# A change to a kernel

A Trainium2 kernel in Tile for eight cores. Each change is traced through the code before it is run; then its result is given, and at the end why.

## The inputs

From the reference program:

~~~python
kernel_name = 'mk_adj_resnorm_d2_adj_r2_ea862b'
~~~

The reference program's inputs, by name, type and shape, before any split over the cores:

~~~text
x: bfloat16 [4096, 256]
adj: bfloat16 [4096, 4096]
L0_gnn_W1: bfloat16 [256, 256]
L0_gnn_b1: bfloat16 [256]
L0_gnn_asrc1: bfloat16 [256]
L0_gnn_adst1: bfloat16 [256]
L0_gnn_W2: bfloat16 [256, 256]
L0_gnn_b2: bfloat16 [256]
L0_gnn_asrc2: bfloat16 [256]
L0_gnn_adst2: bfloat16 [256]
L1_gnn_wq0: bfloat16 [256, 256]
L1_gnn_bq0: bfloat16 [256]
L1_gnn_wk0: bfloat16 [256, 256]
L1_gnn_bk0: bfloat16 [256]
L1_gnn_wv0: bfloat16 [256, 256]
L1_gnn_bv0: bfloat16 [256]
L1_gnn_wres: bfloat16 [256, 256]
L1_gnn_bres: bfloat16 [256]
L1_gnn_wq1: bfloat16 [256, 256]
L1_gnn_bq1: bfloat16 [256]
L1_gnn_wk1: bfloat16 [256, 256]
L1_gnn_bk1: bfloat16 [256]
L1_gnn_wv1: bfloat16 [256, 256]
L1_gnn_bv1: bfloat16 [256]
~~~

## The kernel

This version passes the check below. Parts that the changes do not touch are left out, as marked.

~~~python
# ... lines 1 to 4 stand in the diff
BF = mybir.dt.bfloat16
F32 = mybir.dt.float32
ALU = mybir.AluOpType
ACTF = mybir.ActivationFunctionType
# ... lines 9 to 14 stand in the diff
    return {"adj": (("core_a", "core_b", "hbm"), None)}
def kernel(tc, ins, outs):
    with ExitStack() as es:
        _body(tc, tc.nc, ins, outs[0], es)
def _weave(fg, bg, per):
    bg = iter(bg)
    for _ in fg:
        for _ in range(per):
            f = next(bg, None)
            if f is not None:
                f()
    for f in bg:
        f()
def _body(tc, nc, ins, out, es):
    V, S, G, T = nc.vector, nc.scalar, nc.gpsimd, nc.tensor
    keep = es.enter_context(tc.sbuf_pool(name="keep", bufs=1))
    work = es.enter_context(tc.sbuf_pool(name="work", bufs=2))
    ps_big = es.enter_context(tc.psum_pool(name="ps_big", bufs=4))
    ps_tp = es.enter_context(tc.psum_pool(name="ps_tp", bufs=2))
    ps_mi = es.enter_context(tc.psum_pool(name="ps_mi", bufs=2))
    def K(shape, dt, name):
        return keep.tile(shape, dt, name=name)
    def tp_tile():
        return ps_tp.tile([128, 1024], BF, name="tp")
    def mi_tile():
        return ps_mi.tile([128, 512], F32, name="mi")
    def big_tile():
        return ps_big.tile([128, 512], F32, name="big")
    adjT = K([128, 4, 8, 512], BF, "adjT")
    h1a = [K([128, 8, XW], BF, f"h1a{r}") for r in range(4)]
    ident = K([128, 128], BF, "ident")
    ones = K([128, 128], BF, "ones")
    xown = K([128, 4, 256], BF, "xown")
    h0s = K([128, 4, XW], BF, "h0s")
    x1f = K([128, 4, 256], F32, "x1f")
    h1s = K([128, 4, XW], BF, "h1s")
    x1Ts = K([128, 4, 2, 128], BF, "x1Ts")
    epsc = K([128, 4], F32, "epsc")
    V.memset(epsc[:], -0.5)
    eps5 = K([128, 1], F32, "eps5")
    V.memset(eps5[:], 1e-5)
    eroot = K([128, 1], F32, "eroot")
    pid = nc.sync.partition_id()
    busy = adjT[:, 3, 7, :]
    V.memset(busy, 0.0)
    def warm(ps, n, N=512):
        for _ in range(n):
            T.matmul(ps[:, 0:N], busy[:, 0:128], busy[:, 0:N], start=True, stop=True)
    idle = big_tile()
    warm(idle, 7)
    G.memset(ident[:], 0.0)
    G.affine_select(out=ident[:], in_=ident[:], compare_op=ALU.not_equal, fill=1.0, base=0,
                    pattern=[[-1, 128]], channel_multiplier=1)
    G.memset(ones[:], 1.0)
    g_mask = ExitStack()
    gat = g_mask.enter_context(tc.sbuf_pool(name="gat", bufs=1))
    g_x = ExitStack()
    gx = g_x.enter_context(tc.sbuf_pool(name="gx", bufs=1))
    g_st = ExitStack()
    wst = es.enter_context(tc.sbuf_pool(name="wst", bufs=1, side="right"))
    early = g_st.enter_context(tc.sbuf_pool(name="early", bufs=1, side="right"))
    stage = g_st.enter_context(tc.sbuf_pool(name="stage", bufs=4, side="right"))
# ... lines 77 to 93 stand in the diff
        d = nc.sync.dma_start(out=st[:],
                              in_=ins["adj"].rearrange("(r p) j -> p r j", p=128)[:, :, R * 512:(R + 1) * 512])
        if after is not None:
            tc.add_manual_dep(d.ins, after.ins.name,
                              mybir.DependencyInfo(mybir.DependencyClass.Sync, mybir.DependencyReason.DATA),
                              reason="the row exchange goes first on the DMA rings")
        stages.append(st)
    load_adj(0)
    adiag = early.tile([128, 4, 128], BF, name="adiag")
    load_adj(1)
    W2s, b2s = [], []
    def load_rest(after):
# ... lines 106 to 116 stand in the diff
    wres = wst.tile([128, 2, 256], BF, name="w_wres")
    bqc = [K([128, 2], BF, f"c_bq{i}") for i in range(2)]
    brow = K([128, 3, 256], BF, "brow")
    G.memset(brow[:], 0.0)
    def load_attention_weights():
        for i in range(2):
            for t, w in ((wq, "wq"), (wk, "wk"), (wv, "wv")):
                nc.sync.dma_start(out=t[i][:], in_=ins[f"L1_gnn_{w}{i}"].rearrange("(c p) d -> p c d", p=128))
            nc.sync.dma_start(out=bqc[i][:], in_=ins[f"L1_gnn_bq{i}"].rearrange("(c p) -> p c", p=128),
                              allow_slow_non_contiguous=True)
# ... lines 127 to 165 stand in the diff
        tp = tp_tile()
        for c in range(2):
            T.transpose(tp[:, c * 128:(c + 1) * 128], src[:, c * 128:(c + 1) * 128], ident[:])
        return tp[:, 0:256].rearrange("p (c r) -> p c r", c=2)
    def ecopy(eng, out, in_):
        if eng is S:
            S.copy(out=out, in_=in_)
        else:
            eng.tensor_copy(out=out, in_=in_)
    def gather(cc, sem, dst, src):
        i32 = mybir.dt.int32
        inc = cc.remote_dma_broadcast_einops(dst.bitcast(i32), src.bitcast(i32), remote_sem=sem,
                                             repeat="R p f -> S p R f")
        cc.wait_inc(sem, inc, acquire=[dst])
    def flatT(t):
        return t.rearrange("p c i -> p (c i)")
    cc_stack = ExitStack()
# ... lines 183 to 192 stand in the diff
        for c in range(2):
            for k in range(2):
# ... lines 195 to 201 stand in the diff
        for k in range(2):
            r = rr * 2 + k
            for rt in range(4):
                T.transpose(tp[:, k, rt * 128:(rt + 1) * 128], stages[R][:, rt, r * 128:(r + 1) * 128], ident[:])
        ecopy(eng, adjT[:, rr * 2:rr * 2 + 2, R, :], tp)
    def mask_block(b):
        R, rr = b // 2, b % 2
        V.tensor_scalar(out=mask[:, rr * 2:rr * 2 + 2, R, :], in0=adjT[:, rr * 2:rr * 2 + 2, R, :], scalar1=0.0,
                        scalar2=None, op0=ALU.not_equal)
    g_order = ExitStack()
# ... lines 212 to 235 stand in the diff
        for r in range(4):
            junk = work.tile([128, 256], F32, name="y4", bufs=5)
            V.scalar_tensor_tensor(out=junk[:, 0:128], in0=adiag[:, r, :], scalar=1.0, in1=ident[:], op0=ALU.mult,
# ... lines 239 to 251 stand in the diff
        for r in range(4):
            S.activation(out=Dg[:, r, :], in_=ident[:], func=ACTF.Copy, scale=ug[:, 0, r:r + 1])
        yield
# ... lines 255 to 266 stand in the diff
        ok = K([128, 1], BF, "gok" + tag)
        V.tensor_scalar(out=ok[:], in0=m[:], scalar1=SAFE, scalar2=None, op0=ALU.is_le)
        yield
        ps = mi_tile()
        T.matmul(ps[:, 0:1], ones[:], ok[:], start=True, stop=True)
        yield
        bad = K([128, 1], mybir.dt.int32, "gbad" + tag)
        S.activation(out=bad[:], in_=ps[:, 0:1], func=ACTF.Copy, scale=-1.0, bias=128.0)
        yield bad
    def true_max_gat(Z, sc, hl, x_own, x_of, lateP):
        a = work.tile([128, 512], F32, name="El", bufs=1)
        sd = work.tile([128, 3, 4], F32, name="slow_s", bufs=1)
        nm = work.tile([128, 3, 4], F32, name="slow_m", bufs=1)
        V.tensor_copy(out=sd[:, 0, :], in_=sc[:, :, 1])
        V.tensor_scalar(out=sd[:, 1, :], in0=sc[:, :, 1], scalar1=0.2, scalar2=None, op0=ALU.mult)
# ... lines 282 to 288 stand in the diff
                    for q in range(2):
                        dg = work.tile([128, 128], BF, name="slow_d", bufs=2)
# ... lines 291 to 296 stand in the diff
                                           op1=ALU.max)
                    tp = tp_tile()
                    for r in range(4):
                        m = work.tile([128, 128], BF, name="slow_d", bufs=2)
# ... lines 301 to 315 stand in the diff
            V.memset(P[:], 0.0)
        for rt in range(4):
            Zr = Z[rt][:, 0:257]
            if rt >= 2 and lateP:
                T.matmul(Zr, ident[:], x_own[:, rt, 0:257], start=False, stop=True)
            dg = work.tile([128, 128], BF, name="slow_d", bufs=2)
# ... lines 322 to 328 stand in the diff
                T.transpose(tp[:, r * 128:(r + 1) * 128], P[:, r * 128:(r + 1) * 128], ident[:])
            PT = work.tile([128, 8, 128], BF, name="PT", bufs=3)
# ... lines 331 to 354 stand in the diff
            T.matmul(Z[rt][:, 0:257], P[:, rt * 128:(rt + 1) * 128], x, start=first, stop=last)
    def z_tiles():
        return [big_tile() for _ in range(4)]
# ... lines 358 to 365 stand in the diff
            first, last = n == mms[0], n == mms[-1]
            edge_mm(Z, P, (2, 3) if n < halves else range(4) if n < late_from else (0, 1), x, first, last)
# ... lines 368 to 410 stand in the diff
    bads = {}
    def set_bad(check, tag):
        bads[tag] = next(check)
    def load_bad(tag):
# ... lines 415 to 433 stand in the diff
    hooks[18].append(lambda: next(diag1))
    hooks[20].append(lambda: next(diag1))
    hooks[24].append(lambda: z_self(Z, Dg1[0], h0s))
    check1 = guard(gmx1[:], "1")
    hooks[18].append(lambda: next(check1))
# ... lines 439 to 445 stand in the diff
        if n < LATE1:
            return defer1.tile([128, 512], BF, name="Pm")
# ... lines 448 to 455 stand in the diff
        hb = work.tile([128, 8], BF, name="slow_b", bufs=1)
        hl = [work.tile([128, 4, 8], F32, name=f"slow_h{q}", bufs=1) for q in range(2)]
        for r in range(4):
            V.tensor_copy(out=hb[:], in_=src(r))
            V.tensor_copy(out=hl[0][:, r, :], in_=hb[:])
            V.tensor_tensor(out=hl[1][:, r, :], in0=src(r), in1=hl[0][:, r, :], op=ALU.subtract)
        return hl
    with tc.If(bads["1"]):
        true_max_gat(Z, sc1, split_scores(lambda r: scores_of(h0a[r])[:, :, 0]), h0s,
# ... lines 465 to 473 stand in the diff
        hs = [work.tile([128, 256], BF, name="Zn4", bufs=4) for _ in range(4)]
        late = iter(late)
        def pick(n):
            for _ in range(n):
                f = next(late, None)
                if f is not None:
                    f()
        def norms(a):
            for r in (a, a + 1):
                V.reciprocal(out=rl[:, r:r + 1], in_=Z[r][:, 256:257])
            S.activation(out=hs[a][:], in_=Z[a][:, 0:256], func=ACTF.Relu, scale=rl[:, a:a + 1])
            V.tensor_scalar(out=hs[a + 1][:], in0=Z[a + 1][:, 0:256], scalar1=rl[:, a + 1:a + 2], scalar2=0.0,
                            op0=ALU.mult, op1=ALU.max)
        norms(0)
        pick(3)
        ecopy(V, h1T[:, 0], tpose(hs[0]))
        ecopy(S, h1T[:, 1], tpose(hs[1]))
        send_h1(0)
        for f in late:
# ... lines 493 to 507 stand in the diff
        tp = tp_tile()
        for ci in range(2):
            for co in range(2):
                T.transpose(tp[:, (ci * 2 + co) * 128:(ci * 2 + co + 1) * 128], w[:, co, ci * 128:(ci + 1) * 128], ident[:])
        S.copy(out=dst, in_=tp[:, 0:512].rearrange("p (c o) -> p c o", c=2))
    def prep(i):
        At = K([128, 2, 256], BF, f"A{i}")
        A.append(At)
        for c in range(2):
            ps = mi_tile()
            for o in range(2):
                T.matmul(ps[:, 0:256], wq[i][:, o, c * 128:(c + 1) * 128], wk[i][:, o, :], start=(o == 0),
                         stop=(o == 1))
            S.mul(out=At[:, c, :], in_=ps[:, 0:256], mul=1.0 / 16.0)
            yield
        q = K([128, 2], F32, f"qb{i}")
        qb.append(q)
        ps = mi_tile()
        for c in range(2):
            for o in range(2):
                T.matmul(ps[:, c:c + 1], wk[i][:, o, c * 128:(c + 1) * 128], bqc[i][:, o:o + 1], start=(o == 0),
                         stop=(o == 1))
        S.mul(out=q[:], in_=ps[:, 0:2], mul=1.0 / 16.0)
        yield
        n = 512 if i == 0 else 256
        b = K([128, n], F32, f"bvb{i}")
        ps = mi_tile()
        T.matmul(ps[:, 0:n], ones[:], brow[:].rearrange("p k d -> p (k d)")[:, i * 512:i * 512 + n], start=True, stop=True)
        S.copy(out=b[:], in_=ps[:, 0:n])
        bvb.append(b)
        yield
        transposed_w(wv[i], wvT[i][:, :, 0:256])
        yield
        if i == 0:
            transposed_w(wres, wvT[0][:, :, 256:512])
            yield
    g_order = ExitStack()
    g_order.enter_context(tc.manual_schedule())
    steps, steps1 = prep(0), prep(1)
    epilogue1(late1)
    x1a = x1Ta = None
    def next_exchange():
        nonlocal cc, sems, x1a, x1Ta
        cc_stack.close()
        g_st.close()
        x1p = es.enter_context(tc.sbuf_pool(name="x1p", bufs=1, side="right", reuse_waits="tile"))
        x1a = [x1p.tile([128, 8, 256], BF, name=f"x1a{r}") for r in range(4)]
        x1Ta = [x1p.tile([128, 8, 2, 128], BF, name=f"x1Ta{r}") for r in range(4)]
        cc = cc_stack.enter_context(tc.collective(
            replica_groups=GROUPS, sems=8, shared_outs=[t[:] for t in x1a + x1Ta]))
        sems = list(cc.sems)
    g_x.close()
    g_d2 = ExitStack()
    defer2 = g_d2.enter_context(tc.sbuf_pool(name="defer2", bufs=19, reuse_waits="tile"))
# ... lines 562 to 568 stand in the diff
    diag2 = gat_diag(sc2, "2")
    hooks[7].append(lambda: Dg2.append(next(diag2)))
    hooks[9].append(lambda: next(diag2))
    hooks[12].append(lambda: next(diag2))
    hooks[17].append(lambda: z_self(Z2, Dg2[0], h1s))
    for t in range(8, 22, 2):
        hooks[t].append(lambda: next(steps, None))
    hooks[28].append(next_exchange)
    check2 = guard(gmx2[:], "2")
    hooks[20].append(lambda: key_max(gmx2, h1a))
    hooks[24].append(lambda: next(check2))
# ... lines 580 to 588 stand in the diff
    with tc.If(bads["2"]):
        true_max_gat(Z2, sc2, split_scores(lambda r: scores_of(h1a[r])[:, :, 0]), h1s,
                     lambda r, R: h1a[r][:, bass.ds(R, 1), 0:257].rearrange("p a d -> p (a d)"), lateP2)
    def rstd(rs, mv, k):
        V.tensor_scalar(out=rs[:, 0, k:k + 1], in0=mv, scalar1=1e-5, scalar2=None, op0=ALU.add)
        G.tensor_tensor(out=rs[:, 1, k:k + 1], in0=rs[:, 0, k:k + 1], in1=epsc[:, 0:1], op=ALU.pow)
    def make_q(i, xTr, q, eng=None):
        ps = mi_tile()
        for o in range(2):
            for c in range(2):
                T.matmul(ps[:, o * 128:(o + 1) * 128], A[i][:, c, o * 128:(o + 1) * 128], xTr[:, c, :],
                         start=(c == 0), stop=(c == 1))
        for o in range(2):
            if eng is S:
                S.activation(out=q[:, o, :], in_=ps[:, o * 128:(o + 1) * 128], func=ACTF.Identity, bias=qb[i][:, o:o + 1])
            else:
                V.tensor_scalar(out=q[:, o, :], in0=ps[:, o * 128:(o + 1) * 128], scalar1=qb[i][:, o:o + 1],
                                scalar2=None, op0=ALU.add)
    def mean_rstd(y, mv, k):
        st = work.tile([128, 6], F32, name="bst", bufs=4)
        V.bn_stats(out=st[:], in_=y)
        V.bn_aggr(out=mv[:, k, :], in_=st[:])
    g_order = ExitStack()
    g_order.enter_context(tc.manual_schedule())
    qT0 = K([128, 4, 2, 128], BF, "qT0")
    res = K([128, 4, 256], F32, "res")
    v1s = h1s
    x2Ts = x1Ts
    def e2_rows(b):
        rl = work.tile([128, 4], F32, name="rl", bufs=2)
        mv = work.tile([128, 4, 2], F32, name="bmv")
        rs = work.tile([128, 2, 4], F32, name="brs")
        ys = [work.tile([128, 256], F32, name="y4", bufs=5) for _ in range(2)]
        for k in range(2):
            V.reciprocal(out=rl[:, k:k + 1], in_=Z2[b * 2 + k][:, 256:257])
            S.activation(out=ys[k][:], in_=Z2[b * 2 + k][:, 0:256], func=ACTF.Relu, scale=rl[:, k:k + 1])
        yield
        for k in range(2):
            V.tensor_tensor(out=ys[k][:], in0=ys[k][:], in1=xown[:, b * 2 + k, :], op=ALU.add)
            mean_rstd(ys[k][:], mv, k)
            rstd(rs, mv[:, k, 1:2], k)
        yield
        xs = []
        for k in range(2):
            x = work.tile([128, 256], BF, name="Zn4", bufs=4)
            V.tensor_scalar(out=x[:], in0=ys[k][:], scalar1=mv[:, k, 0:1], scalar2=rs[:, 1, k:k + 1], op0=ALU.subtract,
                            op1=ALU.mult)
            xs.append(x)
        yield
        for k in range(2):
            r = b * 2 + k
            ecopy(V, x1Ts[:, r], tpose(xs[k]))
            gather(cc, sems[r], x1Ta[r].rearrange("p R c i -> p R (c i)"), flatT(x1Ts[:, r]))
        yield
        for k in range(2):
            r = b * 2 + k
            make_q(0, x1Ts[:, r], qT0[:, r], S)
            yield
        for k in range(2):
            r = b * 2 + k
            ps = mi_tile()
            for c in range(2):
                T.matmul(ps[:, 0:256], x1Ts[:, r, c, :], wvT[0][:, c, 0:256], start=(c == 0), stop=(c == 1))
            V.tensor_tensor(out=v1s[:, r, 0:256], in0=ps[:, 0:256], in1=bvb[0][:, 0:256], op=ALU.add)
            gather(cc, sems[4 + r], x1a[r][:], v1s[:, r, 0:256])
            yield
        for k in range(2):
            G.tensor_scalar(out=x1f[:, b * 2 + k, :], in0=ys[k][:], scalar1=mv[:, k, 0:1], scalar2=rs[:, 1, k:k + 1],
                            op0=ALU.subtract, op1=ALU.mult)
        yield
    def residual(r):
        ps = mi_tile()
        T.matmul(ps[:, 0:256], ones[:], brow[:, 1, :], start=True, stop=False)
        for c in range(2):
            T.matmul(ps[:, 0:256], x1Ts[:, r, c, :], wvT[0][:, c, 256:512], start=False, stop=(c == 1))
        S.copy(out=res[:, r, :], in_=ps[:, 0:256])
    e01, e23 = e2_rows(0), e2_rows(1)
    def run(gen, n):
        for _ in range(n):
            next(gen, None)
    run(e01, 3)
    for f in late2:
# ... lines 671 to 677 left out
    x2a = [t[:, :, 0:256] for t in h1a]
    x2Ta = [att.tile([128, 8, 2, 128], BF, name=f"x2Ta{r}") for r in range(4)]
    x2f = att.tile([128, 4, 256], F32, name="x2f")
    qT1, outs_s, v2s = h1T, xown, h0s
    def switch_exchange(n, tiles):
        nonlocal cc, sems
        cc_stack.close()
        cc = cc_stack.enter_context(tc.collective(replica_groups=GROUPS, sems=n, shared_outs=[t[:] for t in tiles]))
        sems = list(cc.sems)
    LAYERS = ((qT0, x1Ta, x1a), (qT1, x2Ta, x2a))
    Ps, stats, Zps = {}, {}, {}
    def scores(i, rt, r):
        qT, xT, _ = LAYERS[i]
        if (i, rt) not in Ps:
            Ps[i, rt] = att.tile([128, 4, 1024], BF, name="P", bufs=4)
            stats[i, rt] = work.tile([128, 2, 8], F32, name="stat", bufs=4)
        P, st = Ps[i, rt], stats[i, rt]
        tiles = []
        for h in range(2):
            ps = big_tile()
            for c in range(2):
                T.matmul(ps[:], qT[:, rt, c, :], xT[r][:, h * 4:(h + 1) * 4, c, :], start=(c == 0), stop=(c == 1))
            tiles.append(ps)
        yield
        for h, ps in enumerate(tiles):
            k = r * 2 + h
            V.tensor_reduce(out=st[:, 0, k:k + 1], in_=ps[:], axis=AX.X, op=ALU.max, negate=True)
            S.activation(out=P[:, r, h * 512:(h + 1) * 512], in_=ps[:], func=ACTF.Exp, bias=st[:, 0, k:k + 1], scale=1.0,
                         accum_out=st[:, 1, k:k + 1])
    nms = {}
    def row_max(i, rt):
        st = stats[i, rt]
        nm = nms[i, rt] = work.tile([128, 12], F32, name="nm", bufs=4)
        V.tensor_reduce(out=nm[:, 0:1], in_=st[:, 0, :], axis=AX.X, op=ALU.min)
        S.activation(out=nm[:, 1:9], in_=st[:, 0, :], func=ACTF.Exp, bias=nm[:, 0:1], scale=-1.0)
    def normalise(i, rt):
        P, st, nm = Ps[i, rt], stats[i, rt], nms[i, rt]
        junk = work.tile([128, 8], F32, name="junk4")
        V.scalar_tensor_tensor(out=junk[:], in0=nm[:, 1:9], scalar=1.0, in1=st[:, 1, :], op0=ALU.mult, op1=ALU.mult,
                               accum_out=nm[:, 9:10])
        V.reciprocal(out=nm[:, 10:11], in_=nm[:, 9:10])
        f = work.tile([128, 8], F32, name="fac", bufs=4)
        V.tensor_scalar(out=f[:], in0=nm[:, 1:9], scalar1=nm[:, 10:11], scalar2=None, op0=ALU.mult)
        for k in range(8):
            Ph = P[:, k // 2, (k % 2) * 512:(k % 2 + 1) * 512]
            if k < ((4, 2, 2, 2), (4, 3, 3, 4))[i][rt]:
                V.tensor_scalar(out=Ph, in0=Ph, scalar1=f[:, k:k + 1], scalar2=None, op0=ALU.mult)
            else:
                G.tensor_scalar(out=Ph, in0=Ph, scalar1=f[:, k:k + 1], scalar2=1.0, op0=ALU.mult, op1=ALU.mult)
    PTs = {}
    def turn(i, rt, r):
        tp = tp_tile()
        for R in range(8):
            T.transpose(tp[:, R * 128:(R + 1) * 128], Ps[i, rt][:, r, R * 128:(R + 1) * 128], ident[:])
        PT = work.tile([128, 8, 128], BF, name="PT", bufs=3)
        V.tensor_tensor(out=PT[:], in0=tp.rearrange("p (R i) -> p R i", R=8),
                        in1=adjT[:, r, :, rt * 128:(rt + 1) * 128], op=ALU.add)
        PTs[i, rt, r] = PT
    def mix(i, rt, r):
        xa = LAYERS[i][2]
        if r == 0:
            Zps[i, rt] = mi_tile()
        PT = PTs.pop((i, rt, r))
        for R in range(8):
            T.matmul(Zps[i, rt][:, 0:256], PT[:, R, :], xa[r][:, R, 0:256], start=(r == 0 and R == 0),
                     stop=(r == 3 and R == 7))
    def finish0(rt):
        Zp = Zps.pop((0, rt))
        V.scalar_tensor_tensor(out=x2f[:, rt, :], in0=Zp[:, 0:256], scalar=0.0, in1=res[:, rt, :], op0=ALU.max,
                               op1=ALU.add)
        x = work.tile([128, 256], BF, name="Zn4", bufs=4)
        S.copy(out=x[:], in_=x2f[:, rt, :])
        yield
        ecopy(V, x2Ts[:, rt], tpose(x))
        gather(cc, sems[rt], x2Ta[rt].rearrange("p R c i -> p R (c i)"), flatT(x2Ts[:, rt]))
        yield
        make_q(1, x2Ts[:, rt], qT1[:, rt])
        yield
        ps = mi_tile()
        for c in range(2):
            T.matmul(ps[:, 0:256], x2Ts[:, rt, c, :], wvT[1][:, c, :], start=(c == 0), stop=(c == 1))
        V.tensor_tensor(out=v2s[:, rt, 0:256], in0=ps[:, 0:256], in1=bvb[1][:], op=ALU.add)
        gather(cc, sems[4 + rt], x2a[rt], v2s[:, rt, 0:256])
        G.tensor_tensor(out=x2f[:, rt, :], in0=x2f[:, rt, :], in1=x1f[:, rt, :], op=ALU.add)
        yield
    def finish1(rt):
        Zp = Zps.pop((1, rt))
        x3 = work.tile([128, 256], F32, name="y4", bufs=5)
        V.scalar_tensor_tensor(out=x3[:], in0=Zp[:, 0:256], scalar=0.0, in1=x2f[:, rt, :], op0=ALU.max, op1=ALU.add)
# ... lines 767 to 769 left out
        S.activation(out=rs[:, 0, 0:1], in_=mv[:, 0, 1:2], func=ACTF.Sqrt, bias=eps5[:])
        V.reciprocal(out=rs[:, 1, 0:1], in_=rs[:, 0, 0:1])
        yield
        V.tensor_scalar(out=outs_s[:, rt, :], in0=x3[:], scalar1=mv[:, 0, 0:1], scalar2=rs[:, 1, 0:1],
                        op0=ALU.subtract, op1=ALU.mult)
        parts = ((0, 128),) if rt < 3 else ((0, 64), (64, 128))
        for k, (a, b) in enumerate(parts):
            gather(cc, sems[rt + k], x1a[rt][a:b], outs_s[a:b, rt, :])
# ... lines 778 to 873 left out
~~~

## The check

Each version is built for the chip and then run in the instruction-level simulator with its race detector on. The run must end, and the outputs must be finite and agree with the reference within bounds. A version can fail by a data race, a semaphore race, a deadlock, NaN or inf, wrong values, a read of memory that it has not written, or a refusal by the build. The simulator fills memory that was never written with NaN and refuses most reads of bytes that still belong to an earlier tile. Tile gives a tile its slot at its first write; tiles of one tag take their slots in the order in which the code first writes them, while other ready work may be reordered; a deadlock over slots is found when the kernel is built.

## Change 1, to the kernel above

~~~diff
--- before.py
+++ after.py
@@ -1,4 +1,5 @@
 from contextlib import ExitStack
+import math
 import concourse.bass as bass
 import concourse.tile as tile
 from concourse import mybir
@@ -9,6 +10,7 @@
 AX = mybir.AxisListType
 GROUPS = [list(range(8))]
 SAFE = 30.0
+CLAMP = 30.0
 LATE1, LATE2 = 24, 20
 XW = 272
 def input_shard_spec():
@@ -77,17 +79,25 @@
     defer1 = g_st.enter_context(tc.sbuf_pool(name="defer1", bufs=10, side="right"))
     mask = gat.tile([128, 4, 8, 512], BF, name="mask")
     h0a = [gx.tile([128, 8, XW], BF, name=f"h0a{r}") for r in range(4)]
-    def load_bc(name):
-        t = early.tile([128, 256], BF, name="bc_" + name)
-        nc.sync.dma_start(out=t[:], in_=ins[name][:].partition_broadcast(128))
+    def load_bias(name):
+        t = early.tile([128, 260], BF, name="b_" + name)
+        V.memset(t[0:1, 256:257], 1.0)
+        nc.sync.dma_start(out=t[0:1, 0:256], in_=ins[name][:].unsqueeze(0))
+        return t
+    def load_cols(a, b):
+        t = early.tile([128, 2, 2], BF, name="c_" + a)
+        for k, name in enumerate((a, b)):
+            nc.sync.dma_start(out=t[:, :, k], in_=ins[name].rearrange("(c p) -> p c", p=128),
+                              allow_slow_non_contiguous=True)
         return t
     def load_wx(name):
-        t = early.tile([128, 2, 258], BF, name="wx_" + name)
+        t = early.tile([128, 2, 260], BF, name="wx_" + name)
         nc.sync.dma_start(out=t[:, :, 0:256], in_=ins[name].rearrange("(c p) d -> p c d", p=128))
         return t
     nc.sync.dma_start(out=xown[:], in_=ins["x"][bass.ds(pid * 512, 512), :].rearrange("(r p) d -> p r d", p=128))
     W1 = load_wx("L0_gnn_W1")
-    a1s, a1d, b1b = load_bc("L0_gnn_asrc1"), load_bc("L0_gnn_adst1"), load_bc("L0_gnn_b1")
+    a1 = load_cols("L0_gnn_asrc1", "L0_gnn_adst1")
+    b1 = load_bias("L0_gnn_b1")
     stages = []
     def load_adj(R, after=None):
         st = stage.tile([128, 4, 512], BF, name="st")
@@ -106,11 +116,11 @@
         for R in range(2, 8):
             load_adj(R, after if R == 2 else None)
             if R == 4:
-                W2s.extend((load_wx("L0_gnn_W2"), load_bc("L0_gnn_asrc2"), load_bc("L0_gnn_adst2")))
+                W2s.extend((load_wx("L0_gnn_W2"), load_cols("L0_gnn_asrc2", "L0_gnn_adst2")))
         for r in range(4):
             nc.sync.dma_start(out=adiag[:, r, :],
                               in_=ins["adj"][r * 128:(r + 1) * 128, bass.ds(pid * 512 + r * 128, 128)])
-        b2s.append(load_bc("L0_gnn_b2"))
+        b2s.append(load_bias("L0_gnn_b2"))
     wq = [wst.tile([128, 2, 256], BF, name=f"w_wq{i}") for i in range(2)]
     wk = [wst.tile([128, 2, 256], BF, name=f"w_wk{i}") for i in range(2)]
     wv = [wst.tile([128, 2, 256], BF, name=f"w_wv{i}") for i in range(2)]
@@ -127,39 +137,49 @@
         nc.sync.dma_start(out=wres[:], in_=ins["L1_gnn_wres"].rearrange("(c p) d -> p c d", p=128))
         for k, name in enumerate(("L1_gnn_bv0", "L1_gnn_bres", "L1_gnn_bv1")):
             nc.sync.dma_start(out=brow[0:1, k, :], in_=ins[name][:].unsqueeze(0))
-    def score_vectors(Wm, a_s, a_d, tag):
-        wc = K([128, 2, 2], F32, "wc" + tag)
-        for c in range(2):
-            for k, a in enumerate((a_s, a_d)):
-                junk = work.tile([128, 256], F32, name="y4", bufs=5)
-                V.scalar_tensor_tensor(out=junk[:], in0=Wm[:, c, 0:256], scalar=1.0, in1=a[:], op0=ALU.mult,
-                                       op1=ALU.mult, accum_out=wc[:, c, k:k + 1])
+    def score_vectors(Wm, a, tag, eng, ps=None):
+        tp = tp_tile()
+        for ci in range(2):
+            for co in range(2):
+                T.transpose(tp[:, (co * 2 + ci) * 128:(co * 2 + ci + 1) * 128], Wm[:, ci, co * 128:(co + 1) * 128], ident[:])
+        WT = work.tile([128, 512], BF, name="E", bufs=3)
+        ecopy(eng, WT[:], tp[:, 0:512])
+        yield
+        if ps is None:
+            ps = mi_tile()
+        for ci in range(2):
+            for co in range(2):
+                T.matmul(ps[:, ci * 2:ci * 2 + 2], WT[:, (co * 2 + ci) * 128:(co * 2 + ci + 1) * 128], a[:, co, :],
+                         start=(co == 0), stop=(co == 1))
         lo = K([128, 2, 2], BF, "wlo" + tag)
-        V.tensor_copy(out=Wm[:, :, 256:258], in_=wc[:])
-        V.tensor_tensor(out=lo[:], in0=wc[:], in1=Wm[:, :, 256:258], op=ALU.subtract)
-        return lo
+        w = ps[:, 0:4].rearrange("p (c k) -> p c k", c=2)
+        V.tensor_copy(out=Wm[:, :, 256:258], in_=w)
+        V.tensor_tensor(out=lo[:], in0=w, in1=Wm[:, :, 256:258], op=ALU.subtract)
+        yield lo
     def score_rows(Wm, lo, tag):
-        wh = K([128, 2, 2], F32, "wh" + tag)
-        wl = K([128, 2, 2], F32, "wl" + tag)
-        V.tensor_copy(out=wh[:], in_=Wm[:, :, 256:258])
-        V.tensor_copy(out=wl[:], in_=lo[:])
+        w = K([128, 2, 2], F32, "wh" + tag)
+        V.tensor_copy(out=w[:, 0, :], in_=Wm[:, :, 257])
+        V.tensor_copy(out=w[:, 1, :], in_=lo[:, :, 1])
         rep = K([128, 2, 2, 128], BF, "wrep" + tag)
         for k in range(2):
             for c in range(2):
-                S.activation(out=rep[:, k, c, :], in_=ones[:], func=ACTF.Copy, scale=(wh if k == 0 else wl)[:, c, 1:2])
+                V.tensor_scalar(out=rep[:, k, c, :], in0=ones[:], scalar1=w[:, k, c:c + 1], scalar2=None, op0=ALU.mult)
         return rep
-    def linear(Wm, lo, bb, xT, hs, ps=None):
-        if ps is None:
-            ps = mi_tile()
+    def row_scores(Wm, lo, xT, out):
+        for k, m in enumerate((Wm[:, :, 256:258], lo)):
             for c in range(2):
-                T.matmul(ps[:, 0:258], xT[:, c, :], Wm[:, c, :], start=(c == 0), stop=False)
-        else:
-            for c in range(2):
-                T.matmul(ps[:, 256:258], xT[:, c, :], Wm[:, c, 256:258], start=(c == 0), stop=False)
+                T.matmul(out, xT[:, c, :], m[:, c, :], start=(k == 0 and c == 0), stop=(k == 1 and c == 1))
+    def features(Wm, b, xT, ps):
+        T.matmul(ps[:, 0:257], ones[0:1, :], b[0:1, 0:257], start=True, stop=False)
         for c in range(2):
-            T.matmul(ps[:, 256:258], xT[:, c, :], lo[:, c, :], start=False, stop=(c == 1))
-        V.tensor_tensor(out=hs[:, 0:256], in0=ps[:, 0:256], in1=bb[:], op=ALU.add)
-        return V.tensor_copy(out=scores_of(hs), in_=ps[:, 256:258])
+            T.matmul(ps[:, 0:256], xT[:, c, :], Wm[:, c, 0:256], start=False, stop=(c == 1))
+    def row_factor(u, ss):
+        S.activation(out=u, in_=ss, func=ACTF.Exp)
+        V.tensor_scalar(out=u, in0=u, scalar1=math.exp(-CLAMP), scalar2=math.exp(CLAMP), op0=ALU.max, op1=ALU.min)
+    def scaled_rows(eng, hs, ps, u):
+        if eng is S:
+            return S.activation(out=hs[:, 0:257], in_=ps[:, 0:257], func=ACTF.Copy, scale=u)
+        return V.tensor_scalar(out=hs[:, 0:257], in0=ps[:, 0:257], scalar1=u, scalar2=None, op0=ALU.mult)
     def scores_of(rows):
         return rows[..., 258:262].bitcast(F32)
     def tpose(src):
@@ -183,10 +203,7 @@
     cc = cc_stack.enter_context(tc.collective(
         replica_groups=GROUPS, sems=8, shared_outs=[t[:] for t in h0a + h1a]))
     sems = list(cc.sems)
-    def gat_g_tiles(tag):
-        return gat.tile([128, 512], BF, name="G" + tag), gat.tile([128, 512], F32, name="sdb" + tag)
-    def gat_g(tiles, xT4, rep, a=0, b=4):
-        Gt, sdb = tiles
+    def gat_g(Gt, xT4, rep, a=0, b=4):
         ps = mi_tile()
         q = slice(a * 128, b * 128)
         n = 0
@@ -195,7 +212,6 @@
                 T.matmul(ps[:, q], rep[:, k, c, :], xT4[:, a:b, c, :], start=(n == 0), stop=(n == 3))
                 n += 1
         S.activation(out=Gt[:, q], in_=ps[:, q], func=ACTF.Exp, scale=0.8)
-        return lambda: S.copy(out=sdb[:, q], in_=ps[:, q])
     def adj_block(b, eng=S):
         R, rr = b // 2, b % 2
         tp = tp_tile().rearrange("p (a i) -> p a i", a=2)
@@ -212,24 +228,39 @@
     g_order.enter_context(tc.manual_schedule())
     G.memset(h0s[:, :, 256:XW], 1.0)
     xoT = early.tile([128, 4, 2, 128], BF, name="xoT")
+    tpx = tp_tile()
     for r in range(4):
-        ecopy(S, xoT[:, r], tpose(xown[:, r, :]))
-    lo1 = score_vectors(W1, a1s, a1d, "1")
+        for c in range(2):
+            T.transpose(tpx[:, (r * 2 + c) * 128:(r * 2 + c + 1) * 128], xown[:, r, c * 128:(c + 1) * 128], ident[:])
+    for eng, h in ((V, 0), (S, 2)):
+        ecopy(eng, xoT[:, h:h + 2], tpx[:, h * 256:(h + 2) * 256].rearrange("p (r c i) -> p r c i", r=2, c=2))
+    vec1 = score_vectors(W1, a1, "1", V, idle)
+    next(vec1)
     feats = []
+    def feature_tile(r):
+        feats.append(mi_tile())
+        features(W1, b1, xoT[:, r], feats[r])
     for r in range(2):
-        feats.append(mi_tile())
-        for c in range(2):
-            T.matmul(feats[r][:, 0:256], xoT[:, r, c, :], W1[:, c, 0:256], start=(c == 0), stop=(c == 1))
-    warm(idle, 2)
+        feature_tile(r)
+    lo1 = next(vec1)
+    scp = big_tile()
+    for r in range(4):
+        row_scores(W1, lo1, xoT[:, r], scp[:, r * 2:r * 2 + 2])
+    scp = scp[:, 0:8].rearrange("p (r k) -> p r k", r=4)
+    u1 = K([128, 4], F32, "u1")
+    row_factor(u1[:], scp[:, :, 0])
+    V.tensor_copy(out=scores_of(h0s), in_=scp)
+    for r in range(4):
+        last = scaled_rows(S if r % 2 else V, h0s[:, r, :], feats[r], u1[:, r:r + 1])
+        gather(cc, sems[r], h0a[r][:], h0s[:, r, :])
+        if r < 2:
+            feature_tile(r + 2)
     rep1 = score_rows(W1, lo1, "1")
-    for r in range(4):
-        last = linear(W1, lo1, b1b, xoT[:, r], h0s[:, r, :], feats[r] if r < 2 else None)
-        gather(cc, sems[r], h0a[r][:], h0s[:, r, :])
     load_rest(last)
     load_attention_weights()
-    G1, sdb1 = gat_g_tiles("1")
+    G1 = gat.tile([128, 512], BF, name="G1")
     adj_block(0)
-    gat_g((G1, sdb1), xoT, rep1)
+    gat_g(G1, xoT, rep1)
     W2, lo2s = W2s[0], []
     adj0 = K([128, 4], F32, "adj0")
     def own_diagonal():
@@ -239,13 +270,11 @@
                                    op1=ALU.mult, accum_out=adj0[:, r:r + 1])
         V.tensor_scalar(out=adj0[:], in0=adj0[:], scalar1=0.0, scalar2=None, op0=ALU.is_equal)
     def gat_diag(sc, tag):
-        ug = K([128, 3, 4], F32, "ug" + tag)
+        ug = K([128, 2, 4], F32, "ug" + tag)
         Dg = gat.tile([128, 4, 128], BF, name="Dg" + tag)
-        S.activation(out=ug[:, 0, :], in_=sc[:, :, 0], func=ACTF.Exp)
-        S.activation(out=ug[:, 1, :], in_=sc[:, :, 0], func=ACTF.Exp, scale=0.2)
-        S.activation(out=ug[:, 2, :], in_=sc[:, :, 1], func=ACTF.Exp, scale=0.8)
+        S.activation(out=ug[:, 0, :], in_=sc[:, :, 0], func=ACTF.Exp, scale=-0.8)
+        S.activation(out=ug[:, 1, :], in_=sc[:, :, 1], func=ACTF.Exp, scale=0.8)
         yield Dg
-        V.tensor_tensor(out=ug[:, 0, :], in0=ug[:, 0, :], in1=ug[:, 2, :], op=ALU.mult)
         V.tensor_tensor(out=ug[:, 0, :], in0=ug[:, 0, :], in1=ug[:, 1, :], op=ALU.max)
         V.tensor_tensor(out=ug[:, 0, :], in0=ug[:, 0, :], in1=adj0[:], op=ALU.mult)
         yield
@@ -255,12 +284,8 @@
     def key_max(gmx, ha):
         for r in range(4):
             V.tensor_reduce(out=gmx[:, r:r + 1], in_=scores_of(ha[r]), axis=AX.XY, op=ALU.max, apply_absolute_value=True)
-    def key_factors(uv, ha, r):
-        s = scores_of(ha[r])
-        S.activation(out=uv[:, 0, r, :], in_=s[:, :, 0], func=ACTF.Exp)
-        S.activation(out=uv[:, 1, r, :], in_=s[:, :, 0], func=ACTF.Exp, scale=0.2)
-        S.mul(out=uv[:, 2, r, :], in_=s[:, :, 0], mul=0.8)
-        S.mul(out=uv[:, 3, r, :], in_=s[:, :, 0], mul=0.2)
+    def key_factors(sk, ha, r):
+        S.activation(out=sk[:, r, :], in_=scores_of(ha[r])[:, :, 0], func=ACTF.Exp, scale=-0.8)
     def guard(maxes, tag):
         m = K([128, 1], F32, "gm" + tag)
         V.tensor_reduce(out=m[:], in_=maxes, axis=AX.X, op=ALU.max)
@@ -282,7 +307,8 @@
         V.tensor_tensor(out=sd[:, 2, :], in0=sc[:, :, 0], in1=sc[:, :, 1], op=ALU.add)
         V.scalar_tensor_tensor(out=sd[:, 2, :], in0=sd[:, 2, :], scalar=0.2, in1=sd[:, 2, :], op0=ALU.mult, op1=ALU.max)
         V.tensor_scalar(out=nm[:, 0, :], in0=sd[:, 2, :], scalar1=-1.0, scalar2=None, op0=ALU.mult)
-        def steps(use):
+        css = []
+        def steps(use, scaled):
             with tc.For_i(0, 8) as R:
                 bc = mi_tile()
                 for r in range(4):
@@ -291,6 +317,9 @@
                         V.tensor_scalar(out=dg[:], in0=ident[:], scalar1=hl[q][:, r, bass.ds(R, 1)], scalar2=None,
                                         op0=ALU.mult)
                         T.matmul(bc[:, r * 128:(r + 1) * 128], ones[:], dg[:], start=(q == 0), stop=(q == 1))
+                if scaled:
+                    css.append(mi_tile())
+                    V.tensor_scalar(out=css[-1][:], in0=bc[:], scalar1=-CLAMP, scalar2=CLAMP, op0=ALU.max, op1=ALU.min)
                 for rt in range(4):
                     S.activation(out=a[:], in_=bc[:], func=ACTF.Identity, bias=sd[:, 1, rt:rt + 1], scale=0.2)
                     V.scalar_tensor_tensor(out=a[:], in0=bc[:], scalar=sd[:, 0, rt:rt + 1], in1=a[:], op0=ALU.add,
@@ -301,15 +330,17 @@
                         V.tensor_copy(out=m[:], in_=mask[:, r, bass.ds(R, 1), rt * 128:(rt + 1) * 128]
                                       .rearrange("p a i -> p (a i)"))
                         T.transpose(tp[:, r * 128:(r + 1) * 128], m[:], ident[:])
-                    pen = work.tile([128, 512], BF, name="E", bufs=5)
+                    pen = work.tile([128, 512], BF, name="E", bufs=3)
                     V.tensor_scalar(out=pen[:], in0=tp[:, 0:512], scalar1=-1.0, scalar2=1e30, op0=ALU.add, op1=ALU.mult)
                     V.tensor_tensor(out=a[:], in0=a[:], in1=pen[:], op=ALU.add)
                     use(R, rt)
         def row_max(R, rt):
             V.tensor_reduce(out=nm[:, 1, rt:rt + 1], in_=a[:], axis=AX.X, op=ALU.max, negate=True)
             V.tensor_tensor(out=nm[:, 0, rt:rt + 1], in0=nm[:, 0, rt:rt + 1], in1=nm[:, 1, rt:rt + 1], op=ALU.min)
-        steps(row_max)
+        steps(row_max, False)
         V.tensor_tensor(out=nm[:, 2, :], in0=sd[:, 2, :], in1=nm[:, 0, :], op=ALU.add)
+        V.tensor_scalar(out=nm[:, 1, :], in0=sc[:, :, 0], scalar1=-CLAMP, scalar2=CLAMP, op0=ALU.max, op1=ALU.min)
+        V.tensor_tensor(out=nm[:, 2, :], in0=nm[:, 2, :], in1=nm[:, 1, :], op=ALU.subtract)
         S.activation(out=nm[:, 2, :], in_=nm[:, 2, :], func=ACTF.Exp)
         V.tensor_tensor(out=nm[:, 2, :], in0=nm[:, 2, :], in1=adj0[:], op=ALU.mult)
         for P in lateP:
@@ -322,7 +353,8 @@
             V.tensor_scalar(out=dg[:], in0=ident[:], scalar1=nm[:, 2, rt:rt + 1], scalar2=None, op0=ALU.mult)
             T.matmul(Zr, dg[:], x_own[:, rt, 0:257], start=True, stop=False)
         def add_keys(R, rt):
-            P = work.tile([128, 512], BF, name="E", bufs=5)
+            P = work.tile([128, 512], BF, name="E", bufs=3)
+            V.tensor_tensor(out=a[:], in0=a[:], in1=css[-1][:], op=ALU.subtract)
             S.activation(out=P[:], in_=a[:], func=ACTF.Exp, bias=nm[:, 0, rt:rt + 1], scale=1.0)
             tp = tp_tile()
             for r in range(4):
@@ -331,24 +363,14 @@
             V.tensor_copy(out=PT[:, 0:4, :], in_=tp[:, 0:512].rearrange("p (k i) -> p k i", k=4))
             for r in range(4):
                 T.matmul(Z[rt][:, 0:257], PT[:, r, :], x_of(r, R), start=False, stop=False)
-        steps(add_keys)
+        steps(add_keys, True)
         zero = work.tile([128, 128], BF, name="slow_d", bufs=2)
         V.memset(zero[:], 0.0)
         for rt in range(2 if lateP else 4):
             T.matmul(Z[rt][:, 0:257], zero[:], x_own[:, rt, 0:257], start=False, stop=True)
-    def edge_exp(Gt, sdb, uv, r, R, on_act, E=None, q=slice(0, 512)):
-        if E is None:
-            E = work.tile([128, 512], BF, name="Ex", bufs=2) if on_act else work.tile([128, 512], BF, name="E", bufs=5)
-        col = [uv[:, k, r, R:R + 1] for k in range(4)]
-        if on_act:
-            t = work.tile([128, 512], F32, name="El", bufs=1)
-            S.activation(out=t[:], in_=sdb[:], func=ACTF.Relu, bias=col[2], scale=0.8)
-            S.activation(out=E[:], in_=t[:], func=ACTF.Exp, bias=col[3])
-        else:
-            V.tensor_scalar(out=E[:, q], in0=Gt[:, q], scalar1=col[0], scalar2=col[1], op0=ALU.mult, op1=ALU.max)
-        return E
-    def edge_mask(E, r, R, P, on_pool, q=slice(0, 512)):
-        (G if on_pool else V).tensor_tensor(out=P[:, q], in0=E[:, q], in1=mask[:, r, R, q], op=ALU.mult)
+    def edges(Gt, sk, r, R, P, on_pool, q=slice(0, 512)):
+        (G if on_pool else V).scalar_tensor_tensor(out=P[:, q], in0=Gt[:, q], scalar=sk[:, r, R:R + 1],
+                                                   in1=mask[:, r, R, q], op0=ALU.max, op1=ALU.mult)
         return P
     def edge_mm(Z, P, rts, x, first, last):
         for rt in rts:
@@ -358,8 +380,8 @@
     def z_self(Z, Dg, xo):
         for r in range(4):
             T.matmul(Z[r][:, 0:257], Dg[:, r, :], xo[:, r, 0:257], start=False, stop=False)
-    def gat_main(order, Z, Gt, sdb, uv, ha, new_p, act_tile, pool_tile, late_from, hooks, halves=0):
-        late, lateP, Es, Ps = [], [], {}, {}
+    def gat_main(order, Z, Gt, sk, ha, new_p, pool_tile, late_from, hooks, halves=0):
+        late, lateP, Ps = [], [], {}
         def mm(n):
             r, R = order[n]
             x, P = ha[r][:, R, 0:257], Ps.pop(n)
@@ -368,43 +390,34 @@
             if n >= late_from:
                 lateP.append(P)
                 late.append(lambda: edge_mm(Z, P, (2, 3), x, first, last))
-        late_keys = ha is h1a
-        def mask_tile(n):
-            if 0 <= n < 32:
+        def edge_tile(n, on_pool):
+            if n < 32 and pool_tile(n) == on_pool:
                 r, R = order[n]
                 if n < halves:
-                    edge_mask(Es.pop(n), r, R, Ps[n], False, hi)
+                    edges(Gt, sk, r, R, Ps[n], on_pool, hi)
                 else:
-                    Ps[n] = edge_mask(Es.pop(n), r, R, new_p(n), pool_tile(n))
-        mms = sorted(range(32), key=lambda n: n + (2.5 if act_tile(n) else 1.5 if pool_tile(n) else 0))
+                    Ps[n] = edges(Gt, sk, r, R, new_p(n), on_pool)
+        mms = sorted(range(32), key=lambda n: n + (1.5 if pool_tile(n) else 0))
         todo = list(mms)
         lo, hi = slice(0, 256), slice(256, 512)
         for n in range(halves):
             r, R = order[n]
-            Es[n] = edge_exp(Gt, sdb, uv, r, R, False, None, lo)
-            Ps[n] = edge_mask(Es[n], r, R, new_p(n), False, lo)
+            Ps[n] = edges(Gt, sk, r, R, new_p(n), False, lo)
             edge_mm(Z, Ps[n], (0, 1), ha[r][:, R, 0:257], n == mms[0], False)
-        for t in range(len(order) + 5):
+        for t in range(len(order) + 3):
             for f in hooks.get(t, ()):
                 f()
-            early_mask = t < 6 and not late_keys
-            if early_mask:
-                mask_tile(t - 1)
-            for n, on_act in ([(k, True) for k in range(3)] if t == 0 else []) + [(t, False), (t + 3, True)]:
-                if n < 32 and act_tile(n) == on_act:
-                    r, R = order[n]
-                    Es[n] = edge_exp(Gt, sdb, uv, r, R, on_act, Es.get(n), hi if n < halves else slice(0, 512))
-            if not early_mask:
-                mask_tile(t - 1)
-            if t >= 3 and todo and (t < 32 or todo[0] < 30):
+            edge_tile(t, False)
+            edge_tile(t + 1, True)
+            if t >= 2 and todo and (t < 32 or todo[0] < 30):
                 mm(todo.pop(0))
         while todo:
             mm(todo.pop(0))
         return late, lateP
     sc1, sc2 = scores_of(h0s), scores_of(h1s)
-    uv1 = K([128, 4, 4, 8], F32, "uv1")
+    sk1 = K([128, 4, 8], F32, "sk1")
     gmx1 = K([128, 4], F32, "gmx1")
-    uv2 = K([128, 4, 4, 8], F32, "uv2")
+    sk2 = K([128, 4, 8], F32, "sk2")
     gmx2 = K([128, 4], F32, "gmx2")
     Z = z_tiles()
     order1 = [(r, R) for r in range(4) for R in range(2)] + [(r, R) for R in range(2, 8) for r in range(4)]
@@ -415,19 +428,19 @@
         bads[tag] = nc.values_load(bads[tag][0:1, 0:1], min_val=0, max_val=128)
     hooks = {t: [] for t in range(40)}
     mask_block(0)
-    key_factors(uv1, h0a, 0)
+    key_factors(sk1, h0a, 0)
     adj_block(2)
+    mask_block(2)
     adj_block(1)
     hooks[17].append(own_diagonal)
     hooks[12].append(lambda: key_max(gmx1, h0a))
-    hooks[2].append(lambda: mask_block(2))
     hooks[3].append(lambda: mask_block(1))
     for r in range(1, 4):
-        hooks[(0, 0, 2, 4)[r]].append(lambda r=r: key_factors(uv1, h0a, r))
+        hooks[(0, 0, 2, 4)[r]].append(lambda r=r: key_factors(sk1, h0a, r))
     for b in range(3, 16):
         t = 1 if b == 3 else 7 + (b - 4) * 14 // 10
         hooks[t].append(lambda b=b: adj_block(b))
-        hooks[min(t + 3, 2 * b + 1)].append(lambda b=b: mask_block(b))
+        hooks[min(t + 3, 2 * b)].append(lambda b=b: mask_block(b))
     Dg1, rep2 = [], []
     diag1 = gat_diag(sc1, "1")
     hooks[16].append(lambda: Dg1.append(next(diag1)))
@@ -439,7 +452,9 @@
     hooks[20].append(lambda: next(check1))
     hooks[22].append(lambda: set_bad(check1, "1"))
     hooks[30].append(lambda: load_bad("1"))
-    hooks[22].append(lambda: lo2s.append(score_vectors(*W2s, "2")))
+    vec2 = score_vectors(*W2s, "2", S)
+    hooks[20].append(lambda: next(vec2))
+    hooks[23].append(lambda: lo2s.append(next(vec2)))
     hooks[29].append(lambda: rep2.append(score_rows(W2, lo2s[0], "2")))
     group = []
     def new_p1(n):
@@ -448,8 +463,7 @@
         if (n - LATE1) % 4 == 0:
             group.append(stage.tile([128, 4, 512], BF, name="st"))
         return group[-1][:, (n - LATE1) % 4, :]
-    late1, lateP1 = gat_main(order1, Z, G1, sdb1, uv1, h0a, new_p1, lambda n: False,
-                              lambda n: n < 29 and n % 2 == 1, LATE1, hooks)
+    late1, lateP1 = gat_main(order1, Z, G1, sk1, h0a, new_p1, lambda n: n < 29 and n % 2 == 1, LATE1, hooks)
     rep2 = rep2[0]
     g_order.close()
     def split_scores(src):
@@ -465,9 +479,15 @@
                      lambda r, R: h0a[r][:, bass.ds(R, 1), 0:257].rearrange("p a d -> p (a d)"), lateP1)
     h1T = K([128, 4, 2, 128], BF, "h1T")
     G.memset(h1s[:, :, 256:XW], 1.0)
-    G2, sdb2 = gat_g_tiles("2")
-    def send_h1(r):
-        linear(W2, lo2s[0], b2s[0], h1T[:, r], h1s[:, r, :])
+    G2 = gat.tile([128, 512], BF, name="G2")
+    u2 = K([128, 4], F32, "u2")
+    def send_h1(r, eng=V):
+        ps = mi_tile()
+        row_scores(W2, lo2s[0], h1T[:, r], ps[:, 258:260])
+        features(W2, b2s[0], h1T[:, r], ps)
+        row_factor(u2[:, r:r + 1], ps[:, 258:259])
+        V.tensor_copy(out=scores_of(h1s[:, r, :]), in_=ps[:, 258:260])
+        scaled_rows(eng, h1s[:, r, :], ps, u2[:, r:r + 1])
         gather(cc, sems[4 + r], h1a[r][:], h1s[:, r, :])
     def epilogue1(late):
         rl = work.tile([128, 4], F32, name="rl", bufs=2)
@@ -493,15 +513,13 @@
             f()
         norms(2)
         send_h1(1)
-        sd0 = gat_g((G2, sdb2), h1T, rep2, 0, 2)
+        gat_g(G2, h1T, rep2, 0, 2)
         ecopy(V, h1T[:, 2], tpose(hs[2]))
         ecopy(V, h1T[:, 3], tpose(hs[3]))
         warm(Z[0], 2)
-        key_factors(uv2, h1a, 0)
-        sd1 = gat_g((G2, sdb2), h1T, rep2, 2, 4)
+        key_factors(sk2, h1a, 0)
+        gat_g(G2, h1T, rep2, 2, 4)
         warm(Z[0], 1)
-        sd0()
-        sd1()
     A, qb, bvb = [], [], []
     wvT = [K([128, 2, 512], BF, "wvT0"), K([128, 2, 256], BF, "wvT1")]
     def transposed_w(w, dst):
@@ -562,7 +580,7 @@
     Z2 = z_tiles()
     hooks = {t: [] for t in range(40)}
     for r in range(1, 4):
-        hooks[(0, 3, 8, 13)[r]].append(lambda r=r: key_factors(uv2, h1a, r))
+        hooks[(0, 3, 8, 13)[r]].append(lambda r=r: key_factors(sk2, h1a, r))
     hooks[2].append(lambda: send_h1(2))
     hooks[4].append(lambda: send_h1(3))
     Dg2 = []
@@ -580,9 +598,9 @@
     hooks[26].append(lambda: next(check2))
     hooks[29].append(lambda: set_bad(check2, "2"))
     hooks[32].append(lambda: load_bad("2"))
-    late2, lateP2 = gat_main([(r, R) for r in range(4) for R in range(8)], Z2, G2, sdb2, uv2, h1a,
-                              lambda n: defer2.tile([128, 512], BF, name="Pm"), lambda n: n % 5 == 2,
-                              lambda n: n < 29 and n % 5 in (2, 4), LATE2, hooks, 2)
+    late2, lateP2 = gat_main([(r, R) for r in range(4) for R in range(8)], Z2, G2, sk2, h1a,
+                              lambda n: defer2.tile([128, 512], BF, name="Pm"), lambda n: n < 29 and n % 5 in (1, 3),
+                              LATE2, hooks, 1)
     for _ in steps:
         pass
     g_order.close()
~~~

### Trace

1. The diff in order.
 - `math` and `CLAMP` are added.
 - `load_bc` becomes `load_bias` (row 0 of a [128,260] tile, a 1.0 in column 256) and `load_cols` ([128,2,2]). `load_wx` widens to 260.
 - `score_vectors` becomes a generator using PE transposes and matmuls (tags `tp`, `E`, and `big`, by the tile `idle`, or `mi`).
 - `score_rows` moves to V. `linear` splits into `row_scores`, `features`, `row_factor` and `scaled_rows`.
 - `sdb` goes. xoT fills from one `tp` tile. `scp` takes a `big` slot.
 - `gat_diag` and `key_factors` change (`ug` has 2 rows, `uv` becomes `sk`).
 - The slow path gains `css` in tag `mi`; `E` falls to 3 bufs.
 - Edge exp and mask fuse into one op on V or G. The loop, hooks and pool pattern shift; layer 2 `halves` becomes 1.

2. Algebra. The old weight was max(e^{.8d}·e^{s}, e^{.2s}) = e^{s}·max(e^{.8d}, e^{-.8s}). The new rows carry u = e^{s}, and P is max(G, sk)·mask with sk = e^{-.8s}. Column 256 is 1·u, so denominator and numerator agree. The diagonal, `scale=-0.8` and `scale=0.8` then max, has the same form. The clamp at 30 equals the guard's SAFE, so it does not alter rows of the fast path beyond rounding. At the bounds, e^{24}·e^{30} fits fp32 and bf16. Bias inside the row survives because the weights sum to one after division. Consistent.

3. `score_vectors`. Block (co*2+ci) holds the transpose of `Wm[:, ci, co*128:...]`: partitions o, columns i. `T.matmul(ps[:, ci*2:ci*2+2], WT[...], a[:, co, :])` sums over o in co=0,1. ci=0 writes columns 0:2, ci=1 columns 2:4. The second `start=True` clears bits of the bank, but the first group is already complete and the Trainium skill's PSUM page says data is kept. `*W2s, "2", S` fits (Wm, a, tag, eng), since `W2s` has two items now. The subtraction reads one PSUM input and one SBUF input: legal.

4. Are unwritten bytes read? `features` reads `b[0:1, 0:257]`: 0:256 from the DMA, 256 from the memset. `Wm` columns 258:260 are never sliced. `load_cols` fills both k. `h0s` column 257 and the tail keep the G memset; 258:262 are written by `V.tensor_copy(out=scores_of(h0s), in_=scp)` before the first gather. No gap.

5. `features` groups: does column 256, which no `stop=True` matmul addresses, matter? `start=True` covers 0:257 and the later matmuls add on 0:256; the read follows completion. The PSUM page says `last_mm` has no observable effect. In `send_h1`, `row_scores` finishes 258:260 before `features` clears the bits of the same bank; nothing accumulates into 258:260 afterwards. Values stay.

6. PSUM sharing. V and S both copy from `tpx`, one bank (8×128 bf16 = 2 KiB). Could they collide? Tile orders same-bank accesses of two engines within a tensor. The same covers S's exp and V's copy on `scp` and on the `send_h1` tile.

7. PSUM slots. `big` has 4: idle, scp, then Z[0..1]; Z[2..3] take the slots of idle and scp, whose last reads (`lo`, the score copy) stand earlier. `mi` has 2: feats[0], feats[1]; in the r loop `scaled_rows` of r=0 precedes `feature_tile(2)`, so that slot frees first; r=1 likewise for tile 3. `vec1` uses `idle`, not `mi`. At hook 23 `vec2` takes an `mi` slot while the guard's was read at hook 22. No cycle.

8. Slow path. Each trip of `steps(add_keys, True)` writes `bc` and `css`: exactly two `mi` slots, with `add_keys` allocating none. `css[-1]` in the second `steps` is that body's tile, written by V before any read. V subtracts PSUM css from SBUF `a`: one PSUM input. Its fp32 write to PSUM is a 4-byte dtype. `nm[:, 1, :]` is reused as scratch only after `row_max` ends. The scaling subtracts clamp(s), matching u in the rows, on the diagonal too. Closed.

9. Mask hooks for layer 1, since pool tile t+1 now runs at step t. Hooks run first in each t.
 - n=1 is (0,1), block 2: moved before the loop, after `adj_block(2)`.
 - n=3 is (1,1), block 2, ready.
 - n=4, block 1, hook 3.
 - n=5 is (2,1), block 3, issued at t=4; its hook is min(4,6)=4, on time.
 - Middle: n=9, block 4, at t=8; hook min(10,8)=8. n=11 at t=10; block 5 has min(11,10)=10.
 - Last: block 15 has adj at 22, mask at 25, needed at 30.

10. Key hooks. Layer 1: r=1 at 0 (pool n=3 at t=2), r=2 at 2 (n=4 at t=4), r=3 at 4 (n=6 at t=6). Layer 2: r=1 at 3, and n=8 (8%5=3, pool) comes at t=7; r=2 at 8, n=16 at t=15; r=3 at 13, n=24 at t=24. `send_h1(2)` and `(3)` at hooks 2 and 4 precede reads of h1a[2], h1a[3].

11. P slots. Layer 1 creation is 0,1,2,3..., monotone; mms run 0,2,1,4,3.... By t=10, eight mms (t=2..9) have freed 0..6 and 8, so slots for 10 and 11 exist among 10. n=24 opens a `stage` group before 25. Layer 2: n=0 in the halves loop (lo); at t=0 its hi half; then pool 1. Twelve late tiles plus a handful in flight stay under 19. `Ps.pop`: t=2 pops 0, t=3 pops 2 (made at t=2), t=4 pops 1. The last mm is 31, which carries `stop`; `start` falls on n=0 for rts (0,1), then (2,3). No deadlock.

12. Pool operands: `Gt`, `sk` and `mask` are SBUF, so GpSimd touches no PSUM. Does `G.scalar_tensor_tensor` build with op0 max, op1 mult? The kernel uses G for `tensor_scalar` and `tensor_tensor` with similar operators; the Trainium skill does not say whether this opcode is accepted there. It stays a residual build risk.

13. Space and sync. `sdb`, `Ex`, two `E` slots and the wide `bc_` tiles go, while additions are small. `last` is now the S instruction of r=3, whose result serves as the manual dependency; the row gathers, acquires and sems are untouched. `early` closes at hook 28, after the last `W2`/`b2` use at hook 4.

14. Weighing: no certain fault was found. The riskiest new access is pool tile n=5 reading mask block 3 at t=4, closed by `hooks[min(t + 3, 2 * b)]` giving 4, run before `edge_tile`. The remaining doubt is the Pool opcode in step 12. The forecast is that it passes.

Verdict before the run: it passes the check (chance of passing: 77 in 100).

### Result

The version was refused by the build.

~~~text
ValueError: I-368: Engine Pool is invalid for TensorScalarPtr instruction. Must be DVE. A scalar_tensor_tensor runs only on the Vector engine (DVE), and the compiler refuses the program. Use nc.vector.scalar_tensor_tensor
~~~

## Trying a fix

Step 12 flagged this opcode. Message I-368 refuses TensorScalarPtr on Engine Pool: `edges` with `on_pool` true calls `G.scalar_tensor_tensor`, in both layers. A repair needs accepted forms: Vector takes the max by `sk` into `P`, and Pool keeps the mask product.

~~~diff
--- before.py
+++ after.py
@@ -370,6 +370,10 @@
             T.matmul(Z[rt][:, 0:257], zero[:], x_own[:, rt, 0:257], start=False, stop=True)
     def edges(Gt, sk, r, R, P, on_pool, q=slice(0, 512)):
-        (G if on_pool else V).scalar_tensor_tensor(out=P[:, q], in0=Gt[:, q], scalar=sk[:, r, R:R + 1],
-                                                   in1=mask[:, r, R, q], op0=ALU.max, op1=ALU.mult)
+        if on_pool:
+            V.tensor_scalar(out=P[:, q], in0=Gt[:, q], scalar1=sk[:, r, R:R + 1], scalar2=None, op0=ALU.max)
+            G.tensor_tensor(out=P[:, q], in0=P[:, q], in1=mask[:, r, R, q], op=ALU.mult)
+        else:
+            V.scalar_tensor_tensor(out=P[:, q], in0=Gt[:, q], scalar=sk[:, r, R:R + 1],
+                                   in1=mask[:, r, R, q], op0=ALU.max, op1=ALU.mult)
         return P
     def edge_mm(Z, P, rts, x, first, last):
~~~

Pool now gets only `tensor_tensor`, in place as the kernel already does on `x2f`, and Vector gets the scalar form. Tile orders the two over `P`; no new tile is taken, and P slots keep their order. The max is rounded to bf16 before a mask of 0 or 1, so values hold. The main risk is a second fault that the early refusal hid, such as space or a PSUM group. Chance of passing: 77 in 100.

The patched version passed the check.

The run confirms that the refusal is gone and the check passes; the patched version was not run on a chip. The patch cures the fault for the check. It gives up the fusion on the Pool tiles, where Vector takes the max and Pool waits for it. A `pool_tile` that is false for every n would also avoid the opcode, at the price of Pool's share of the edge work.

## Why change 1 failed

The rule comes from the message: a `scalar_tensor_tensor` is accepted on the Vector engine only. Before the change, V or S made the edge tile `E`, and `edge_mask` gave Pool only a `tensor_tensor`. The fusion in `edges` kept the choice `(G if on_pool else V)` but applied it to the fused opcode.

On a chip. The build refuses this version, so no program exists and nothing reaches a chip.

The trace in hindsight. Step 12 reached the deciding line and asked the right question, "Does `G.scalar_tensor_tensor` build with op0 max, op1 mult?". It then left it as "a residual build risk", and step 14 weighed it as a remaining doubt, named the read of mask block 3 as the riskiest access, and forecast a pass, which was wrong. The support offered was that G runs `tensor_scalar` and `tensor_tensor`; those are other instructions and say nothing of this one.

The printed code leaned the other way: each `scalar_tensor_tensor` printed from the passing kernel is issued on `V`, and the old edge path gave G only the mask product, keeping the scalar op on V or S. That pattern suggests the limit without proving it. The patched version returns to that split for the Pool tiles and keeps the fused op on V for the others.

Steps 4, 7, 9 and 11 hold on unwritten bytes, PSUM slots, mask hooks and `P` slots; the patched version takes no new tile and passed.

To carry over. When a change fuses two elementwise ops into a `scalar_tensor_tensor` and keeps a choice of engine such as `(G if on_pool else V)`, check that the fused instruction itself is accepted on Pool; here the message allows it on the Vector engine only, though `tensor_tensor` and `tensor_scalar` run on G.
